# A change to a kernel

A Trainium2 kernel in Tile for eight cores. Each change is traced through the code before it is run; then its result is given, and at the end why.

## The inputs

From the reference program:

~~~python
kernel_name = 'mk_prb_d1_jaxref_r4_d640e3'
~~~

The reference program's inputs, by name, type and shape, before any split over the cores:

~~~text
L0_attn_hidden_states: bfloat16 [16, 512, 256]
L0_attn_up_w: bfloat16 [512, 256]
L0_attn_gate_w: bfloat16 [512, 256]
L0_attn_conv_w: bfloat16 [512, 4]
L0_attn_conv_b: bfloat16 [512]
L0_attn_q_w: bfloat16 [64, 512]
L0_attn_k_w: bfloat16 [64, 512]
L0_attn_g_w: bfloat16 [64, 512]
L0_attn_g_b: bfloat16 [64]
L0_attn_tau_w: bfloat16 [64, 512]
L0_attn_tau_b: bfloat16 [64]
L0_attn_ig_w1: bfloat16 [16, 512]
L0_attn_ig_w2: bfloat16 [512, 16]
L0_attn_ig_b2: bfloat16 [512]
L0_attn_residual_weight: bfloat16 [512]
L0_attn_norm_weight: bfloat16 [512]
L0_attn_down_w: bfloat16 [256, 512]
L0_ffn_w1_w: bfloat16 [1024, 256]
L0_ffn_w1_s: bfloat16 [1024]
L0_ffn_w2_w: bfloat16 [1024, 256]
L0_ffn_w2_s: bfloat16 [1024]
L0_ffn_h1_w: bfloat16 [1024, 1024]
L0_ffn_h1_s: bfloat16 [1024]
L0_ffn_h2_w: bfloat16 [1024, 1024]
L0_ffn_h2_s: bfloat16 [1024]
L0_ffn_w3_w: bfloat16 [256, 1024]
L0_ffn_w3_s: bfloat16 [256]
~~~

## The kernel

This version passes the check below.

~~~python
import numpy as np
import ml_dtypes
from concourse import mybir
from concourse.bass import AP
BF = mybir.dt.bfloat16
F = mybir.dt.float32
U8 = mybir.dt.uint8
AF = mybir.ActivationFunctionType
OP = mybir.AluOpType
ALL8 = ("core_a", "core_b", "hbm")
def input_shard_spec():
    return {
        "L0_attn_hidden_states": (ALL8, None, None),
        "L0_ffn_w1_w": (ALL8, None),
        "L0_ffn_w2_w": (ALL8, None),
        "L0_ffn_h1_w": (ALL8, None),
        "L0_ffn_h2_w": (ALL8, None),
        "L0_ffn_w3_w": (None, ALL8),
    }
LEVELS_FINE = (16, 8, 4, 2, 1)
def _masks():
    m = np.zeros((128, 6, 32), np.uint8)
    j = np.arange(32)[:, None]
    i = np.arange(32)[None, :]
    for n, h in enumerate(LEVELS_FINE):
        ok = (j // (2 * h) == i // (2 * h)) & (j % (2 * h) < h) & (i % (2 * h) >= h)
        m[:, n, :] = np.tile(ok, (4, 1))
    m[:, 5, :] = np.tile(j == i, (4, 1))
    return m
def kernel(tc, ins, outs):
    nc = tc.nc
    V, G, S, T = nc.vector, nc.gpsimd, nc.scalar, nc.tensor
    A = lambda n: ins["L0_attn_" + n]
    W = lambda n: ins["L0_ffn_" + n]
    import contextlib
    with contextlib.ExitStack() as es:
        p = es.enter_context(tc.sbuf_pool(name="main", bufs=1))
        wk = es.enter_context(tc.sbuf_pool(name="work", bufs=2))
        pp = es.enter_context(tc.psum_pool(name="psum", bufs=1))
        def mm():
            return pp.tile([128, 512], F, tag="mm", bufs=6, name="mm")
        def tp(shape, dt):
            return pp.tile(shape, dt, tag="tp", bufs=2, name="tp")
        EN = mybir.EngineType
        es.enter_context(tc.manual_schedule(engines={EN.Activation, EN.DVE, EN.PE, EN.Pool, EN.SP}))
        ident = p.tile([128, 128], BF, name="ident")
        x_sb = p.tile([128, 8, 256], BF, name="x_sb")
        xv = A("hidden_states").rearrange("b (t p) d -> p b t d", p=128)
        w12 = p.tile([128, 2, 256], BF, name="w12")
        upw = p.tile([128, 4, 256], BF, name="upw", tag="sh0")
        h1w = p.tile([128, 1024], BF, name="h1w", tag="sh1")
        qkgt = p.tile([128, 2, 512], BF, name="qkgt", tag="sh2")
        gatew = p.tile([128, 4, 256], BF, name="gatew", tag="downT")
        ig1w = p.tile([16, 512], BF, name="ig1w")
        ig2w = p.tile([128, 4, 16], BF, name="ig2w")
        h2w = p.tile([128, 1024], BF, name="h2w", tag="sh4")
        w3w = p.tile([128, 2, 128], BF, name="w3w")
        downw = p.tile([128, 2, 512], BF, name="downw", tag="sh5")
        cwb = p.tile([128, 4, 4], BF, name="cwb")
        msk = p.tile([128, 6, 32], U8, name="msk")
        NA, NB = 22, 30
        vrowA = p.tile([NA, 128], BF, name="vrowA")
        vrowB = p.tile([NB, 128], BF, name="vrowB")
        off, vsrc = {}, {}
        for vrow, grp in ((vrowA, (("cb", A("conv_b"), 4), ("s1", W("w1_s"), 8), ("s2", W("w2_s"), 8), ("s3", W("w3_s"), 2))),
                          (vrowB, (("sh1", W("h1_s"), 8), ("sh2", W("h2_s"), 8), ("igb", A("ig_b2"), 4),
                                   ("rw", A("residual_weight"), 4), ("nw", A("norm_weight"), 4)))):
            r0 = 0
            for nm, src, n in grp:
                off[nm] = (vrow is vrowB, r0)
                vsrc[nm] = (vrow[r0:r0 + n, :], src.rearrange("(t p) -> t p", p=128))
                r0 += n
        for nm in ("g_b", "tau_b"):
            off[nm] = (True, r0)
            vsrc[nm] = (vrowB[r0:r0 + 1, :].rearrange("o (b k) -> o b k", b=2), A(nm).rearrange("(o b k) -> o b k", o=1, b=1).to_broadcast([1, 2, 64]))
            r0 += 1
        col = lambda nm, i=0: vecs[off[nm][0]][:, off[nm][1] + i:off[nm][1] + i + 1]
        Q, Q2 = nc.sync.dma_start, nc.scalar.dma_start
        Q3 = nc.gpsimd.dma_start
        Q(out=x_sb[:, 0:4, :], in_=xv[:, 0])
        Q2(out=ident[:], in_=nc.inline_tensor(np.eye(128, dtype=ml_dtypes.bfloat16), name="identity_c")[:, :])
        Q(out=w12[:, 0], in_=W("w1_w")[:, :])
        Q2(out=w12[:, 1], in_=W("w2_w")[:, :])
        Q(out=upw[:], in_=A("up_w").rearrange("(t p) i -> p t i", p=128))
        Q(out=x_sb[:, 4:8, :], in_=xv[:, 1])
        Q(out=h1w[:], in_=W("h1_w")[:, :])
        for k in ("s1", "s2", "cb", "s3"):
            Q3(out=vsrc[k][0], in_=vsrc[k][1])
        Q(out=cwb[:], in_=A("conv_w").rearrange("(t p) w -> p t w", p=128))
        Q(out=h2w[:], in_=W("h2_w")[:, :])
        Q(out=w3w[:], in_=W("w3_w").rearrange("(t p) c -> p t c", p=128))
        for n, nm in enumerate(("q_w", "k_w", "g_w", "tau_w")):
            Q(out=qkgt[64 * (n % 2):64 * (n % 2) + 64, n // 2, :], in_=A(nm)[:, :])
        for k in ("sh1", "sh2", "igb", "rw", "nw", "g_b", "tau_b"):
            Q(out=vsrc[k][0], in_=vsrc[k][1])
        Q(out=ig1w[:], in_=A("ig_w1")[:, :])
        Q(out=ig2w[:], in_=A("ig_w2").rearrange("(t p) r -> p t r", p=128))
        Q(out=gatew[:], in_=A("gate_w").rearrange("(t p) i -> p t i", p=128))
        Q(out=downw[:], in_=A("down_w").rearrange("(t p) d -> p t d", p=128))
        Q(out=msk[:], in_=nc.inline_tensor(_masks(), name="level_masks_c")[:, :, :])
        epsc = p.tile([128, 1], F, name="epsc")
        V.memset(epsc[:], 1e-5)
        S.preload_act_table_set("natural_log_exp_and_others")
        mhalf = p.tile([128, 8], F, name="mhalf")
        V.memset(mhalf[:], -0.5)
        lnc = p.tile([128, 1], F, name="lnc")
        V.memset(lnc[:], float(8 * np.log(2.0)))
        ones1 = p.tile([128, 2], BF, name="ones1")
        V.memset(ones1[:], 1.0)
        onesf = p.tile([128, 1], F, name="onesf")
        V.memset(onesf[:], 1.0)
        xT = p.tile([128, 4, 2, 516], BF, name="xT", tag="r2")
        V.memset(xT[:, :, :, 0:4], 0.0)
        ones_bd = p.tile([128, 128], BF, name="ones_bd")
        V.memset(ones_bd[:], 0.0)
        V.memset(ones_bd[0:64, 0:64], 1.0)
        V.memset(ones_bd[64:128, 64:128], 1.0)
        igA = p.tile([128, 4, 32], BF, name="igA")
        V.memset(igA[:], 0.0)
        igB = p.tile([128, 4, 4, 32], BF, name="igB")
        V.memset(igB[:], 0.0)
        fd = p.tile([128, 2, 4, 32], BF, name="fd")
        AT = p.tile([128, 2, 4, 512], BF, name="AT")
        G.memset(fd[:], 0.0)
        for b in range(2):
            base = AT[:, b, 0, 0:128]
            (ps_, pn_), (is_, in_) = base.ap
            G.memset(AP(base.tensor, base.offset, [(ps_, pn_), (640, 4), (is_, in_)]), 0.0)
        st = p.tile([128, 8, 6], F, name="st")
        mv = p.tile([128, 8, 2], F, name="mv")
        rstd = p.tile([128, 8], F, name="rstd")
        xn = p.tile([128, 8, 256], BF, name="xn", tag="sh8")
        xnT = p.tile([128, 2, 1024], BF, name="xnT")
        mA = p.tile([128, 4, 128], BF, name="mA")
        mB = p.tile([128, 8, 128], BF, name="mB", tag="sh6")
        mC = p.tile([128, 10, 128], BF, name="mC", tag="sh7")
        eA = p.tile([128, 8, 4, 128], BF, name="eA", tag="r1")
        eB = p.tile([128, 8, 8, 128], BF, name="eB", tag="r0")
        eC = p.tile([128, 8, 10, 128], BF, name="eC")
        shT = p.tile([128, 4, 2, 512], BF, name="shT")
        sg = p.tile([128, 4, 2, 512], BF, name="sg")
        hA = p.tile([128, 8, 1024], BF, name="hA")
        hB = p.tile([128, 8, 1024], BF, name="hB")
        vecs = [p.tile([128, NA], F, name="vecA"), p.tile([128, NB], F, name="vecB")]
        cw = p.tile([128, 4, 4], F, name="cw")
        gbh = p.tile([128, 5], F, name="gbh")
        def transposed(src, name, idx, eng):
            out = p.tile([128, 2, 512], BF, name=name)
            ps = tp([128, 2, 4, 128], BF)
            for a in range(2):
                for c in range(4):
                    T.transpose(ps[:, a, c, :], idx(src, a, c), ident[:])
            eng(out[:], ps[:].rearrange("p a c d -> p a (c d)"))
            return out
        def stat(t):
            V.bn_stats(st[:, t, :], x_sb[:, t, :])
            V.bn_aggr(mv[:, t, :], st[:, t, :])
        def rstd_of(b):
            sl = slice(4 * b, 4 * b + 4)
            S.activation(rstd[:, sl], mv[:, sl, 1], AF.Ln, bias=epsc[:, 0:1])
            S.activation(rstd[:, sl], rstd[:, sl], AF.Exp, scale=-0.5)
        def vec_of(i, vrow, n):
            ps = tp([128, n], BF)
            T.transpose(ps[:], vrow[:], ident[0:n, 0:n])
            V.tensor_copy(vecs[i][:], ps[:])
        def normed(b):
            for t in range(4 * b, 4 * b + 4):
                V.tensor_scalar(xn[:, t, :], x_sb[:, t, :], mv[:, t, 0:1], rstd[:, t:t + 1], op0=OP.subtract, op1=OP.mult)
        def xnT_of(b):
            ps = tp([128, 2, 4, 128], BF)
            for t in range(4):
                for kt in range(2):
                    T.transpose(ps[:, kt, t, :], xn[:, 4 * b + t, kt * 128:kt * 128 + 128], ident[:])
            S.copy(xnT[:, 0, 512 * b:512 * b + 512], ps[:, 0].rearrange("p t c -> p (t c)"))
            V.tensor_copy(xnT[:, 1, 512 * b:512 * b + 512], ps[:, 1].rearrange("p t c -> p (t c)"))
        def up(t, b, ev):
            ps = mm()
            for kt in range(2):
                T.matmul(ps[:], lhsT=upT[:, kt, t * 128:t * 128 + 128], rhs=xnT[:, kt, b * 512:b * 512 + 512], start=kt == 0, stop=kt == 1)
            ev(xT[:, t, b, 4:516], ps[:])
        def gate(t, b):
            ps = mm()
            for kt in range(2):
                T.matmul(ps[:], lhsT=gateT[:, kt, t * 128:t * 128 + 128], rhs=xnT[:, kt, b * 512:b * 512 + 512], start=kt == 0, stop=kt == 1)
            th = p.tile([128, 512], F, name="th", tag=f"th{(t + b) % 2}")
            S.activation(th[:], ps[:], AF.Tanh, scale=0.5)
            V.scalar_tensor_tensor(sg[:, t, b, :], th[:], 1.0, ps[:], op0=OP.add, op1=OP.mult)
        cvs = {}
        def conv(t):
            E = G if t == 2 else V
            c0 = cvs[t] = wk.tile([128, 2, 512], BF, name=f"c0_{t}", bufs=1)
            c1 = p.tile([128, 2, 512], BF, name="c1", tag="th0" if t != 2 else "th1")
            if t == 2:
                E.tensor_scalar(c0[:], xT[:, t, :, 1:513], cw[:, t, 0:1], col("cb", t), op0=OP.mult, op1=OP.add)
            else:
                S.activation(c0[:], xT[:, t, :, 1:513], AF.Identity, bias=col("cb", t), scale=cw[:, t, 0:1])
            yield
            for j in range(1, 4):
                E.tensor_scalar(c1[:], xT[:, t, :, 1 + j:513 + j], cw[:, t, j:j + 1], 0.0, op0=OP.mult, op1=OP.add)
                yield
                E.tensor_tensor(c0[:], c0[:], c1[:], op=OP.add)
                yield
        def conv_silu(t):
            S.activation(shT[:, t], cvs[t][:], AF.Silu)
        def l1(b, m):
            pa, pb = mm(), mm()
            for w, ps in ((0, pa), (1, pb)):
                for kt in range(2):
                    T.matmul(ps[:], lhsT=eA[:, m, 2 * w + kt, :], rhs=xnT[:, kt, b * 512:b * 512 + 512], start=kt == 0, stop=kt == 1)
            sil = wk.tile([128, 512], BF, name="sil", bufs=3)
            S.activation(sil[:], pa[:], AF.Silu, scale=col("s1", m))
            V.scalar_tensor_tensor(hA[:, m, b * 512:b * 512 + 512], pb[:], col("s2", m), sil[:], op0=OP.mult, op1=OP.mult)
        def take(gen, n):
            for _ in range(n):
                if next(gen, 0) == 0:
                    return
        with tc.collective(replica_groups=[list(range(8))], shared_outs=[eA[:], eB[:], eC[:]], sems=3) as cc:
            def share(i, e, m):
                n = cc.remote_dma_broadcast_einops(e[:], m[:], remote_sem=cc.sems[i], repeat="R p f g -> S p R f g")
                cc.wait_inc(cc.sems[i], n, acquire=[e[:]])
            ps = tp([128, 4, 128], BF)
            for n in range(4):
                T.transpose(ps[:, n, :], w12[:, n // 2, (n % 2) * 128:(n % 2) * 128 + 128], ident[:])
            S.copy(mA[:], ps[:])
            share(0, eA, mA)
            for t in range(4):
                stat(t)
            rstd_of(0)
            stat(4)
            normed(0)
            upT = transposed(upw, "upT", lambda s, a, c: s[:, c, a * 128:a * 128 + 128], S.copy)
            xnT_of(0)
            for t in range(5, 8):
                stat(t)
            up(2, 0, S.copy)
            rstd_of(1)
            normed(1)
            S.preload_act_table_set("silu_and_others")
            up(0, 0, S.copy)
            up(1, 0, S.copy)
            up(3, 0, S.copy)
            vec_of(0, vrowA, NA)
            V.tensor_copy(cw[:], cwb[:])
            xnT_of(1)
            ps = tp([128, 8, 128], BF)
            for n in range(8):
                T.transpose(ps[:, n, :], h1w[:, n * 128:n * 128 + 128], ident[:])
            S.copy(mB[:], ps[:])
            c_ = {t: conv(t) for t in range(4)}
            up(2, 1, V.tensor_copy)
            up(0, 1, V.tensor_copy)
            share(1, eB, mB)
            take(c_[2], 1)
            up(1, 1, S.copy)
            up(3, 1, S.copy)
            take(c_[0], 3)
            l1(0, 0)
            take(c_[0], 2)
            l1(0, 1)
            ps = tp([128, 8, 128], BF)
            for n in range(8):
                T.transpose(ps[:, n, :], h2w[:, n * 128:n * 128 + 128], ident[:])
            S.copy(mC[:, 0:8], ps[:])
            for n in range(2):
                V.tensor_scalar(w3w[:, n, :], w3w[:, n, :], col("s3", n), None, op0=OP.mult)
            ps = tp([128, 2, 128], BF)
            for n in range(2):
                T.transpose(ps[:, n, :], w3w[:, n, :], ident[:])
            S.copy(mC[:, 8:10], ps[:])
            take(c_[0], 2)
            take(c_[1], 1)
            take(c_[2], 2)
            share(2, eC, mC)
            take(c_[2], 4)
        for m in range(2, 8):
            l1(0, m)
            take(c_[1], 1)
            if m == 3:
                conv_silu(0)
            if m == 5:
                wT = transposed(qkgt, "wT", lambda s, a, c: s[:, a, c * 128:c * 128 + 128], S.copy)
        take(c_[3], 1)
        for m in range(8):
            l1(1, m)
            if m < 6:
                take(c_[3], 1)
            if m == 1:
                conv_silu(1)
            if m == 6:
                conv_silu(3)
                vec_of(1, vrowB, NB)
        V.tensor_scalar(gbh[:, 0:1], col("tau_b"), 0.5, None, op0=OP.mult)
        V.tensor_scalar(gbh[:, 1:5], vecs[1][:, off["igb"][1]:off["igb"][1] + 4], 0.5, None, op0=OP.mult)
        conv_silu(2)
        hC = hA
        outb = p.tile([128, 8, 256], BF, name="outb", tag="sh8")
        acc = p.tile([128, 8, 256], F, name="acc")
        queue = []
        def hidden_group(src, dst, e, snm, m, t0, t1):
            def mms():
                ps = mm()
                for k in range(8):
                    T.matmul(ps[:, 0:t1 - t0], lhsT=e[:, m, k, :], rhs=src[:, k, t0:t1], start=k == 0, stop=k == 7)
                return ps
            return mms, lambda ps: S.activation(dst[:, m, t0:t1], ps[:, 0:t1 - t0], AF.Gelu, scale=col(snm, m))
        def final_group(tt):
            def mms():
                ps = mm()
                for k in range(8):
                    T.matmul(ps[:, 0:256], lhsT=hC[:, k, tt * 128:tt * 128 + 128], rhs=eC[:, k, 8:10, :].rearrange("p a c -> p (a c)"), start=k == 0, stop=k == 7)
                return ps
            return mms, lambda ps: V.tensor_add(outb[:, tt, :], ps[:, 0:256], acc[:, tt, :])
        h1_groups = [[hidden_group(hA, hB, eB, "sh1", m, 512 * b, 512 * b + 512) for m in range(8)] for b in range(2)]
        queue += h1_groups[0] + h1_groups[1][:4] + [hidden_group(hB, hC, eC, "sh2", m, 0, 512) for m in range(8)]
        queue_b1 = h1_groups[1][4:]
        held = []
        def ffn(n=1, hold=False):
            for _ in range(min(n, len(queue))):
                mms, ev = queue.pop(0)
                ps = mms()
                held.append((ev, ps))
            if not hold:
                release()
        def release():
            while held:
                ev, ps = held.pop(0)
                ev(ps)
        tau = p.tile([128, 512], F, name="tau", tag="sh0")
        u = p.tile([128, 512], F, name="u", tag="sh1")
        g = p.tile([128, 512], F, name="g", tag="sh3")
        lg = p.tile([128, 512], F, name="lg", tag="sh6")
        gt = p.tile([128, 512], F, name="gt", tag="sh4")
        c = p.tile([128, 512], F, name="c", tag="sh2")
        kf = p.tile([128, 512], F, name="kf", tag="sh7")
        nn = p.tile([128, 512], F, name="nn")
        ksq = p.tile([128, 512], BF, name="ksq")
        qs = p.tile([128, 512], BF, name="qs")
        kn = p.tile([128, 512], BF, name="kn")
        def proj(n):
            ps = mm()
            for kt in (0, 1, 3, 2):
                for b in range(2):
                    T.matmul(ps[64 * b:64 * b + 64, :], lhsT=wT[:, n // 2, kt * 128 + (n % 2) * 64:kt * 128 + (n % 2) * 64 + 64],
                             rhs=shT[:, kt, b, :], start=kt == 0, stop=kt == 2)
            return ps
        pt = proj(3)
        S.activation(tau[:], pt[:], AF.Tanh, bias=gbh[:, 0:1], scale=0.5)
        pg = proj(2)
        V.tensor_scalar(u[:], pg[:], col("g_b"), None, op0=OP.add)
        V.tensor_scalar(tau[:], tau[:], 0.5, 0.5, op0=OP.mult, op1=OP.add)
        S.preload_act_table(AF.Softplus)
        S.activation(g[:], pg[:], AF.Softplus, bias=col("g_b"))
        S.preload_act_table_set("natural_log_exp_and_others")
        pk = proj(1)
        S.square(ksq[:], pk[:])
        V.tensor_copy(kf[:], pk[:])
        pq = proj(0)
        V.tensor_scalar(lg[:], g[:], 2.0 ** -63, None, op0=OP.max)
        V.tensor_mul(gt[:], g[:], tau[:])
        V.tensor_scalar(qs[:], pq[:], 0.5 * 64 ** -0.5, None, op0=OP.mult)
        S.activation(lg[:], lg[:], AF.Ln)
        V.tensor_tensor_scan(c[:], onesf[:].to_broadcast([128, 512]), gt[:], 0.0, op0=OP.mult, op1=OP.add)
        pn = tp([128, 512], F)
        T.matmul(pn[:], lhsT=ones_bd[:], rhs=ksq[:], start=True, stop=True)
        ffn(6, hold=True)
        V.tensor_scalar(nn[:], pn[:], 1e-24, None, op0=OP.max)
        S.activation(nn[:], nn[:], AF.Ln, scale=65536.0)
        nref = p.tile([128, 3], F, name="nref")
        cr = c[:].rearrange("p (n w) -> p n w", w=128)
        V.tensor_scalar(nref[:], cr[:, 0:3, 127], -1.0, None, op0=OP.mult)
        FINE = (64, 32, 16, 8, 4, 2, 1)
        X = {}
        xt_ = p.tile([128, 2, 512], BF, name="x_big")
        X[256], X[128] = xt_[:, 0], xt_[:, 1]
        dd, dpair, xpair = {}, {}, {}
        for i in range(0, 7, 2):
            n = min(2, 7 - i)
            dt_ = wk.tile([128, n, 512], mybir.dt.float16, name=f"d{i}", tag=f"c0_{i // 2}", bufs=1)
            xt_ = p.tile([128, n, 512], BF, name=f"x{i}", **({"tag": ("upT", None, "gateT", None, "wT")[i]} if i < 6 else {}))
            for k in range(n):
                dd[FINE[i + k]], X[FINE[i + k]] = dt_[:, k], xt_[:, k]
            dpair[i], xpair[i] = dt_, xt_
        def split(a, h):
            return a.rearrange("p (n two h) -> p n two h", two=2, h=h)
        def diff(h, E):
            cv, dv = split(c[:], h), split(dd[h], h)
            ref = cv[:, :, 0, h - 1:h].to_broadcast([128, 256 // h, h])
            E.tensor_tensor(dv[:, :, 0, :], cv[:, :, 0, :], ref, op=OP.subtract)
            E.tensor_tensor(dv[:, :, 1, :], ref, cv[:, :, 1, :], op=OP.subtract)
        for h in (4, 2, 1, 8):
            diff(h, G)
        for h in (64, 32, 16):
            diff(h, V)
        V.tensor_tensor(lg[:], lg[:], u[:], op=OP.min)
        V.tensor_mul(lg[:], lg[:], tau[:])
        V.scalar_tensor_tensor(lg[:], nn[:], -0.5, lg[:], op0=OP.mult, op1=OP.add)
        pos = lambda h, n, r: (X[h][:, 2 * h * n:2 * h * n + h], X[h][:, 2 * h * n + h:2 * h * n + 2 * h], nref[:, r:r + 1], cr[:, r, 127:128])
        for h, n, r in ((256, 0, 1), (128, 0, 0), (128, 1, 2)):
            k_, q_, nr, rf = pos(h, n, r)
            o = 2 * h * n
            S.activation(k_, c[:, o:o + h], AF.Exp, bias=nr)
            S.activation(q_, c[:, o + h:o + 2 * h], AF.Exp, bias=rf, scale=-1.0)
        S.activation(xpair[0][:], dpair[0][:], AF.Exp)
        S.activation(lg[:], lg[:], AF.Exp, bias=lnc[:, 0:1])
        V.tensor_mul(kn[:], kf[:], lg[:])
        S.activation(X[16], dd[16], AF.Exp)
        S.activation(xpair[4][:], dpair[4][:], AF.Exp)
        S.activation(xpair[6][:], dpair[6][:], AF.Exp)
        S.activation(X[8], dd[8], AF.Exp)
        S.preload_act_table(AF.Gelu)
        def scale_x(h):
            xv_ = split(X[h], h)
            V.tensor_mul(xv_[:, :, 0, :], xv_[:, :, 0, :], split(kn[:], h)[:, :, 0, :])
            V.tensor_mul(xv_[:, :, 1, :], xv_[:, :, 1, :], split(qs[:], h)[:, :, 1, :])
        vtok = p.tile([128, 8, 512], BF, name="vtok")
        vT = p.tile([128, 4, 2, 512], BF, name="vT", tag="vx")
        zs = []
        def z_of(b):
            ps = tp([128, 512], F)
            for g_ in range(4):
                T.matmul(ps[32 * g_:32 * g_ + 32, :], lhsT=igA[:, g_, :], rhs=xT[:, g_, b, 4:516], start=True, stop=True, tile_position=(0, 32 * g_))
            z = wk.tile([128, 512], BF, name="z")
            V.tensor_copy(z[:], ps[:])
            zs.append(z)
        def value(t):
            for b in range(2):
                ps = mm()
                T.matmul(ps[:], lhsT=ig2T[:, t * 128:t * 128 + 128], rhs=zs[b][:], start=True, stop=True)
                th = p.tile([128, 512], F, name="th", tag=f"th{(t + b) % 2}")
                S.activation(th[:], ps[:], AF.Tanh, bias=gbh[:, 1 + t:2 + t], scale=0.5)
                V.scalar_tensor_tensor(vT[:, t, b, :], th[:], 1.0, xT[:, t, b, 4:516], op0=OP.add, op1=OP.mult)
        def vtok_of(b, tt):
            ps = tp([128, 2, 4, 128], BF)
            for d in range(2):
                for t in range(4):
                    T.transpose(ps[:, d, t, :], vT[:, t, b, (tt + d) * 128:(tt + d) * 128 + 128], ident[:])
            S.copy(vtok[:, 4 * b + tt:4 * b + tt + 2, :], ps[:].rearrange("p d t c -> p d (t c)"))
        def lv():
            return [tp([128, 512], F) for _ in range(2)]
        def score256():
            ps = lv()
            x_ = X[256]
            for J in range(2):
                for b in range(2):
                    T.matmul(ps[b][:, J * 256:J * 256 + 256], lhsT=x_[64 * b:64 * b + 64, J * 128:J * 128 + 128], rhs=x_[64 * b:64 * b + 64, 256:512], start=True, stop=True)
            for b in range(2):
                V.tensor_copy(AT[:, b, 0:2, 256:512], ps[b][:].rearrange("p (j i) -> p j i", j=2))
        def score128():
            ps = lv()
            x_ = X[128]
            for n in range(2):
                for b in range(2):
                    T.matmul(ps[b][:, n * 128:n * 128 + 128], lhsT=x_[64 * b:64 * b + 64, n * 256:n * 256 + 128],
                             rhs=x_[64 * b:64 * b + 64, n * 256 + 128:n * 256 + 256], start=True, stop=True)
            for b in range(2):
                base = AT[:, b, 0, 128:256]
                (ps_, pn_), (is_, in_) = base.ap
                V.tensor_copy(AP(base.tensor, base.offset, [(ps_, pn_), (1280, 2), (is_, in_)]), ps[b][:, 0:256].rearrange("p (j i) -> p j i", j=2))
        def dview(p0, p1, c0, w, b):
            base = AT[p0:p1, b, 0, c0:c0 + w]
            (ps_, pn_), (is_, in_) = base.ap
            return AP(base.tensor, base.offset, [(ps_, pn_), (640, 4), (is_, in_)])
        def fine(ps, o, L, R):
            for n in range(16):
                for b in range(2):
                    sl = slice(64 * b, 64 * b + 64)
                    po = 32 * (n % 4)
                    T.matmul(ps[b][po:po + 32, o + (n // 4) * 32:o + (n // 4) * 32 + 32], lhsT=L[sl, n * 32:n * 32 + 32],
                             rhs=R[sl, n * 32:n * 32 + 32], start=True, stop=True, tile_position=(64 * b, po))
        def fine_out(ps, o, n):
            for b in range(2):
                V.copy_predicated(fd[:, b], msk[:, n:n + 1, :].to_broadcast([128, 4, 32]),
                                  ps[b][:, o:o + 128].rearrange("p (j i) -> p j i", j=4))
        def score_mid():
            ps = lv()
            for n in range(4):
                for b in range(2):
                    sl = slice(64 * b, 64 * b + 64)
                    T.matmul(ps[b][0:64, n * 64:n * 64 + 64], lhsT=X[64][sl, n * 128:n * 128 + 64], rhs=X[64][sl, n * 128 + 64:n * 128 + 128], start=True, stop=True)
            for n in range(8):
                for b in range(2):
                    sl = slice(64 * b, 64 * b + 64)
                    po = 64 * (n % 2)
                    T.matmul(ps[b][po:po + 32, 256 + (n // 2) * 32:256 + (n // 2) * 32 + 32], lhsT=X[32][sl, n * 64:n * 64 + 32],
                             rhs=X[32][sl, n * 64 + 32:n * 64 + 64], start=True, stop=True, tile_position=(64 * b, po))
            fine(ps, 384, X[16], X[16])
            for b in range(2):
                V.tensor_copy(dview(0, 64, 64, 64, b), ps[b][0:64, 0:256].rearrange("p (j i) -> p j i", j=4))
                for gq in range(2):
                    V.tensor_copy(dview(64 * gq, 64 * gq + 32, 64 * gq + 32, 32, b), ps[b][64 * gq:64 * gq + 32, 256:384].rearrange("p (j i) -> p j i", j=4))
            fine_out(ps, 384, 0)
        def score_fine():
            ps = lv()
            for n, h in enumerate((8, 4, 2, 1)):
                fine(ps, 128 * n, X[h], X[h])
            for n in range(4):
                fine_out(ps, 128 * n, n + 1)
        def score_diag():
            ps = lv()
            fine(ps, 0, kn, qs)
            fine_out(ps, 0, 5)
            for gq in range(4):
                for b in range(2):
                    V.tensor_copy(dview(32 * gq, 32 * gq + 32, 32 * gq, 32, b), fd[32 * gq:32 * gq + 32, b])
        xg = p.tile([128, 4, 2, 512], BF, name="xg", tag="vx")
        rms = p.tile([128, 8], F, name="rms")
        downT = p.tile([128, 4, 256], BF, name="downT")
        xsqs = {}
        def down_weights():
            ps = tp([128, 4, 2, 128], BF)
            for c_i in range(4):
                for hh in range(2):
                    T.transpose(ps[:, c_i, hh, :], downw[:, hh, c_i * 128:c_i * 128 + 128], ident[:])
            for c_i in range(4):
                V.tensor_scalar(downT[:, c_i, :], ps[:, c_i].rearrange("p h d -> p (h d)"), col("nw", c_i), None, op0=OP.mult)
        def attend(b, t):
            ps = mm()
            for J in range(4):
                T.matmul(ps[:, J * 128:512], lhsT=vtok[:, 4 * b + J, t * 128:t * 128 + 128], rhs=AT[:, b, J, J * 128:512], start=J == 0, stop=J == 3)
            og = wk.tile([128, 512], BF, name="og")
            V.scalar_tensor_tensor(og[:], shT[:, t, b, :], col("rw", t), ps[:], op0=OP.mult, op1=OP.add)
            V.tensor_mul(xg[:, t, b, :], og[:], sg[:, t, b, :])
            xsqs[b, t] = wk.tile([128, 512], BF, name=f"xsq{t}", bufs=1)
            V.tensor_mul(xsqs[b, t][:], xg[:, t, b, :], xg[:, t, b, :])
        def rms_of(b):
            ps = tp([128, 4], F)
            for tt in range(4):
                for t in range(4):
                    T.matmul(ps[:, tt:tt + 1], lhsT=xsqs[b, t][:, tt * 128:tt * 128 + 128], rhs=ones1[:, 0:1], start=t == 0, stop=t == 3)
            sl = slice(4 * b, 4 * b + 4)
            V.tensor_scalar(rms[:, sl], ps[:], 1.0 / 512, 4e-5, op0=OP.mult, op1=OP.add)
            G.tensor_tensor(rms[:, sl], rms[:, sl], mhalf[:, 0:4], op=OP.pow)
        def down(b, tt):
            ps = tp([128, 256], F)
            for t in range(4):
                T.matmul(ps[:], lhsT=xg[:, t, b, tt * 128:tt * 128 + 128], rhs=downT[:, t, :], start=t == 0, stop=t == 3)
            i = 4 * b + tt
            V.scalar_tensor_tensor(acc[:, i, :], ps[:], rms[:, i:i + 1], x_sb[:, i, :], op0=OP.mult, op1=OP.add)
        def ig_weights():
            V.tensor_copy(igB[:, :, :, 0:16], ig2w[:].unsqueeze(2).to_broadcast([128, 4, 4, 16]))
            ps = tp([128, 4, 16], BF)
            for c_i in range(4):
                T.transpose(ps[:, c_i, :], ig1w[:, c_i * 128:c_i * 128 + 128], ident[0:16, 0:16])
            S.copy(igA[:, :, 0:16], ps[:])
            out = p.tile([128, 512], BF, name="ig2T", tag="mA")
            ps = tp([128, 4, 128], BF)
            for c_i in range(4):
                T.transpose(ps[:, c_i, :], igB[:, c_i].rearrange("p g r -> p (g r)"), ident[:])
            S.copy(out[:], ps[:].rearrange("p c d -> p (c d)"))
            return out
        scale_x(256)
        scale_x(128)
        release()
        ig2T = ig_weights()
        ffn()
        score256()
        for h in (64, 32, 16):
            scale_x(h)
        z_of(0)
        z_of(1)
        ffn()
        score128()
        value(0)
        ffn()
        score_mid()
        value(1)
        ffn()
        for h in (8, 4, 2, 1):
            scale_x(h)
        value(2)
        ffn()
        score_fine()
        value(3)
        ffn()
        score_diag()
        gateT = transposed(gatew, "gateT", lambda s, a, c: s[:, c, a * 128:a * 128 + 128], S.copy)
        ffn()
        gate(0, 0)
        vtok_of(0, 0)
        vtok_of(0, 2)
        ffn()
        gate(1, 0)
        attend(0, 0)
        ffn()
        gate(2, 0)
        attend(0, 1)
        ffn()
        gate(3, 0)
        attend(0, 2)
        down_weights()
        ffn()
        attend(0, 3)
        vtok_of(1, 0)
        vtok_of(1, 2)
        ffn()
        rms_of(0)
        gate(0, 1)
        ffn()
        for tt in range(4):
            down(0, tt)
        gate(1, 1)
        ffn(40)
        gath = [p.tile([128, 8, n, 256], BF, name=f"gath{i}", tag=f"r{i}") for i, n in enumerate((4, 2, 2))]
        ov = outs[0].rearrange("(r b) (t p) d -> p r b t d", p=128, b=2)
        h2 = [hidden_group(hB, hC, eC, "sh2", m, 512 + 256 * h, 768 + 256 * h) for h in range(2) for m in range(8)]
        fin = [final_group(tt) for tt in range(8)]
        with tc.collective(replica_groups=[list(range(8))], shared_outs=[g_[:] for g_ in gath], sems=4) as cc:
            def send(i, dst, t0, t1):
                n = cc.remote_dma_broadcast_einops(dst, outb[:, t0:t1, :], remote_sem=cc.sems[i], repeat="R p f g -> S p R f g")
                cc.wait_inc(cc.sems[i], n, acquire=[dst])
                for tt in range(t0, t1):
                    nc.sync.dma_start(out=ov[:, :, tt // 4, tt % 4, :], in_=dst[:, :, tt - t0, :])
            def run(groups):
                for mms, ev in groups:
                    ev(mms())
            run(queue_b1[0:1])
            run(fin[0:4])
            send(0, gath[0][:], 0, 4)
            gate(2, 1)
            attend(1, 0)
            run(queue_b1[1:2])
            gate(3, 1)
            attend(1, 1)
            run(queue_b1[2:3])
            attend(1, 2)
            run(queue_b1[3:4])
            attend(1, 3)
            run(h2[0:2])
            rms_of(1)
            run(h2[2:4])
            for tt in range(4):
                down(1, tt)
            run(h2[4:9])
            run(fin[4:6])
            send(1, gath[1][:], 4, 6)
            run(h2[9:16])
            run(fin[6:7])
            send(2, gath[2][:, :, 0:1, :], 6, 7)
            run(fin[7:8])
            send(3, gath[2][:, :, 1:2, :], 7, 8)
~~~

## The check

Each version is built for the chip and then run in the instruction-level simulator with its race detector on. The run must end, and the outputs must be finite and agree with the reference within bounds. A version can fail by a data race, a semaphore race, a deadlock, NaN or inf, wrong values, a read of memory that it has not written, or a refusal by the build. The simulator fills memory that was never written with NaN and refuses most reads of bytes that still belong to an earlier tile. Tile gives a tile its slot at its first write; tiles of one tag take their slots in the order in which the code first writes them, while other ready work may be reordered; a deadlock over slots is found when the kernel is built.

## Change 1, to the kernel above

~~~diff
--- before.py
+++ after.py
@@ -87,12 +87,12 @@
         for k in ("s1", "s2", "cb", "s3"):
             Q3(out=vsrc[k][0], in_=vsrc[k][1])
         Q(out=cwb[:], in_=A("conv_w").rearrange("(t p) w -> p t w", p=128))
+        for k in ("sh1", "sh2", "igb", "rw", "nw", "g_b", "tau_b"):
+            Q(out=vsrc[k][0], in_=vsrc[k][1])
         Q(out=h2w[:], in_=W("h2_w")[:, :])
         Q(out=w3w[:], in_=W("w3_w").rearrange("(t p) c -> p t c", p=128))
         for n, nm in enumerate(("q_w", "k_w", "g_w", "tau_w")):
             Q(out=qkgt[64 * (n % 2):64 * (n % 2) + 64, n // 2, :], in_=A(nm)[:, :])
-        for k in ("sh1", "sh2", "igb", "rw", "nw", "g_b", "tau_b"):
-            Q(out=vsrc[k][0], in_=vsrc[k][1])
         Q(out=ig1w[:], in_=A("ig_w1")[:, :])
         Q(out=ig2w[:], in_=A("ig_w2").rearrange("(t p) r -> p t r", p=128))
         Q(out=gatew[:], in_=A("gate_w").rearrange("(t p) i -> p t i", p=128))
@@ -166,13 +166,12 @@
         def normed(b):
             for t in range(4 * b, 4 * b + 4):
                 V.tensor_scalar(xn[:, t, :], x_sb[:, t, :], mv[:, t, 0:1], rstd[:, t:t + 1], op0=OP.subtract, op1=OP.mult)
-        def xnT_of(b):
-            ps = tp([128, 2, 4, 128], BF)
-            for t in range(4):
-                for kt in range(2):
-                    T.transpose(ps[:, kt, t, :], xn[:, 4 * b + t, kt * 128:kt * 128 + 128], ident[:])
-            S.copy(xnT[:, 0, 512 * b:512 * b + 512], ps[:, 0].rearrange("p t c -> p (t c)"))
-            V.tensor_copy(xnT[:, 1, 512 * b:512 * b + 512], ps[:, 1].rearrange("p t c -> p (t c)"))
+        def xnT_of(b, e0, e1):
+            for kt, e in ((0, e0), (1, e1)):
+                ps = tp([128, 4, 128], BF)
+                for t in range(4):
+                    T.transpose(ps[:, t, :], xn[:, 4 * b + t, kt * 128:kt * 128 + 128], ident[:])
+                e(xnT[:, kt, 512 * b:512 * b + 512], ps[:].rearrange("p t c -> p (t c)"))
         def up(t, b, ev):
             ps = mm()
             for kt in range(2):
@@ -186,19 +185,20 @@
             S.activation(th[:], ps[:], AF.Tanh, scale=0.5)
             V.scalar_tensor_tensor(sg[:, t, b, :], th[:], 1.0, ps[:], op0=OP.add, op1=OP.mult)
         cvs = {}
-        def conv(t):
-            E = G if t == 2 else V
-            c0 = cvs[t] = wk.tile([128, 2, 512], BF, name=f"c0_{t}", bufs=1)
-            c1 = p.tile([128, 2, 512], BF, name="c1", tag="th0" if t != 2 else "th1")
-            if t == 2:
-                E.tensor_scalar(c0[:], xT[:, t, :, 1:513], cw[:, t, 0:1], col("cb", t), op0=OP.mult, op1=OP.add)
+        def conv(t, E, b0=0, b1=2):
+            if t not in cvs:
+                cvs[t] = wk.tile([128, 2, 512], BF, name=f"c0_{t}", bufs=1)
+            c0 = cvs[t][:, b0:b1]
+            c1 = p.tile([128, b1 - b0, 512], BF, name="c1", tag="th0" if E is V else "th1")
+            if E is G:
+                E.tensor_scalar(c0, xT[:, t, b0:b1, 1:513], cw[:, t, 0:1], col("cb", t), op0=OP.mult, op1=OP.add)
             else:
-                S.activation(c0[:], xT[:, t, :, 1:513], AF.Identity, bias=col("cb", t), scale=cw[:, t, 0:1])
+                S.activation(c0, xT[:, t, b0:b1, 1:513], AF.Identity, bias=col("cb", t), scale=cw[:, t, 0:1])
             yield
             for j in range(1, 4):
-                E.tensor_scalar(c1[:], xT[:, t, :, 1 + j:513 + j], cw[:, t, j:j + 1], 0.0, op0=OP.mult, op1=OP.add)
+                E.tensor_scalar(c1[:], xT[:, t, b0:b1, 1 + j:513 + j], cw[:, t, j:j + 1], 0.0, op0=OP.mult, op1=OP.add)
                 yield
-                E.tensor_tensor(c0[:], c0[:], c1[:], op=OP.add)
+                E.tensor_tensor(c0, c0, c1[:], op=OP.add)
                 yield
         def conv_silu(t):
             S.activation(shT[:, t], cvs[t][:], AF.Silu)
@@ -228,35 +228,36 @@
             rstd_of(0)
             stat(4)
             normed(0)
+            stat(5)
+            stat(6)
             upT = transposed(upw, "upT", lambda s, a, c: s[:, c, a * 128:a * 128 + 128], S.copy)
-            xnT_of(0)
-            for t in range(5, 8):
-                stat(t)
+            xnT_of(0, S.copy, V.tensor_copy)
+            stat(7)
             up(2, 0, S.copy)
             rstd_of(1)
             normed(1)
-            S.preload_act_table_set("silu_and_others")
             up(0, 0, S.copy)
             up(1, 0, S.copy)
             up(3, 0, S.copy)
             vec_of(0, vrowA, NA)
             V.tensor_copy(cw[:], cwb[:])
-            xnT_of(1)
             ps = tp([128, 8, 128], BF)
             for n in range(8):
                 T.transpose(ps[:, n, :], h1w[:, n * 128:n * 128 + 128], ident[:])
             S.copy(mB[:], ps[:])
-            c_ = {t: conv(t) for t in range(4)}
+            share(1, eB, mB)
+            S.preload_act_table_set("silu_and_others")
+            xnT_of(1, V.tensor_copy, V.tensor_copy)
+            cA, cB, cC = conv(2, G), conv(0, V), conv(1, V)
             up(2, 1, V.tensor_copy)
+            take(cA, 2)
             up(0, 1, V.tensor_copy)
-            share(1, eB, mB)
-            take(c_[2], 1)
+            l1(0, 0)
             up(1, 1, S.copy)
             up(3, 1, S.copy)
-            take(c_[0], 3)
-            l1(0, 0)
-            take(c_[0], 2)
             l1(0, 1)
+            take(cB, 3)
+            l1(0, 2)
             ps = tp([128, 8, 128], BF)
             for n in range(8):
                 T.transpose(ps[:, n, :], h2w[:, n * 128:n * 128 + 128], ident[:])
@@ -267,31 +268,34 @@
             for n in range(2):
                 T.transpose(ps[:, n, :], w3w[:, n, :], ident[:])
             S.copy(mC[:, 8:10], ps[:])
-            take(c_[0], 2)
-            take(c_[1], 1)
-            take(c_[2], 2)
             share(2, eC, mC)
-            take(c_[2], 4)
-        for m in range(2, 8):
+            take(cA, 5)
+        cD, cE = conv(3, G, 1, 2), conv(3, V, 0, 1)
+        take(cD, 7)
+        for m in range(3, 8):
             l1(0, m)
-            take(c_[1], 1)
-            if m == 3:
-                conv_silu(0)
+            if m < 7:
+                take(cB, 1)
             if m == 5:
-                wT = transposed(qkgt, "wT", lambda s, a, c: s[:, a, c * 128:c * 128 + 128], S.copy)
-        take(c_[3], 1)
+                take(cC, 1)
         for m in range(8):
             l1(1, m)
             if m < 6:
-                take(c_[3], 1)
+                take(cC, 1)
             if m == 1:
-                conv_silu(1)
+                conv_silu(0)
+            if m == 4:
+                wT = transposed(qkgt, "wT", lambda s, a, c: s[:, a, c * 128:c * 128 + 128], S.copy)
             if m == 6:
-                conv_silu(3)
+                take(cE, 1)
                 vec_of(1, vrowB, NB)
         V.tensor_scalar(gbh[:, 0:1], col("tau_b"), 0.5, None, op0=OP.mult)
         V.tensor_scalar(gbh[:, 1:5], vecs[1][:, off["igb"][1]:off["igb"][1] + 4], 0.5, None, op0=OP.mult)
+        take(cE, 6)
+        conv_silu(1)
         conv_silu(2)
+        conv_silu(3)
+        S.preload_act_table(AF.Gelu)
         hC = hA
         outb = p.tile([128, 8, 256], BF, name="outb", tag="sh8")
         acc = p.tile([128, 8, 256], F, name="acc")
@@ -310,17 +314,41 @@
                     T.matmul(ps[:, 0:256], lhsT=hC[:, k, tt * 128:tt * 128 + 128], rhs=eC[:, k, 8:10, :].rearrange("p a c -> p (a c)"), start=k == 0, stop=k == 7)
                 return ps
             return mms, lambda ps: V.tensor_add(outb[:, tt, :], ps[:, 0:256], acc[:, tt, :])
-        h1_groups = [[hidden_group(hA, hB, eB, "sh1", m, 512 * b, 512 * b + 512) for m in range(8)] for b in range(2)]
-        queue += h1_groups[0] + h1_groups[1][:4] + [hidden_group(hB, hC, eC, "sh2", m, 0, 512) for m in range(8)]
-        queue_b1 = h1_groups[1][4:]
+        gath = [p.tile([128, 8, n, 256], BF, name=f"gath{i}", tag=f"r{i}") for i, n in enumerate((4, 2, 2))]
+        ov = outs[0].rearrange("(r b) (t p) d -> p r b t d", p=128, b=2)
+        ccs = []
+        def send(i, dst, t0, t1):
+            if not ccs:
+                ccs.append(es.enter_context(tc.collective(replica_groups=[list(range(8))], shared_outs=[g_[:] for g_ in gath], sems=4)))
+            cc = ccs[0]
+            n = cc.remote_dma_broadcast_einops(dst, outb[:, t0:t1, :], remote_sem=cc.sems[i], repeat="R p f g -> S p R f g")
+            cc.wait_inc(cc.sems[i], n, acquire=[dst])
+            for tt in range(t0, t1):
+                nc.sync.dma_start(out=ov[:, :, tt // 4, tt % 4, :], in_=dst[:, :, tt - t0, :])
+        def sender(group, *a):
+            mms, ev = group
+            def ev2(ps):
+                ev(ps)
+                send(*a)
+            return mms, ev2
+        def h1g(b, m):
+            return hidden_group(hA, hB, eB, "sh1", m, 512 * b, 512 * b + 512)
+        def h2g(m, t0, t1):
+            return hidden_group(hB, hC, eC, "sh2", m, t0, t1)
+        queue += [h1g(0, m) for m in range(8)] + [h1g(1, m) for m in range(4)] + [h2g(m, 0, 512) for m in range(8)]
+        queue += [final_group(0), final_group(1), final_group(2), sender(final_group(3), 0, gath[0][:], 0, 4)]
+        queue += [h1g(1, m) for m in range(4, 8)] + [h2g(m, 512, 768) for m in range(8)] + [h2g(0, 768, 1024)]
+        queue += [final_group(4), sender(final_group(5), 1, gath[1][:], 4, 6)]
+        queue += [h2g(m, 768, 1024) for m in range(1, 8)]
+        queue += [sender(final_group(6), 2, gath[2][:, :, 0:1, :], 6, 7), sender(final_group(7), 3, gath[2][:, :, 1:2, :], 7, 8)]
         held = []
         def ffn(n=1, hold=False):
             for _ in range(min(n, len(queue))):
                 mms, ev = queue.pop(0)
                 ps = mms()
                 held.append((ev, ps))
-            if not hold:
-                release()
+                if not hold:
+                    release()
         def release():
             while held:
                 ev, ps = held.pop(0)
@@ -343,31 +371,36 @@
                     T.matmul(ps[64 * b:64 * b + 64, :], lhsT=wT[:, n // 2, kt * 128 + (n % 2) * 64:kt * 128 + (n % 2) * 64 + 64],
                              rhs=shT[:, kt, b, :], start=kt == 0, stop=kt == 2)
             return ps
+        ffn(2, hold=True)
+        pk = proj(1)
         pt = proj(3)
+        release()
+        V.tensor_copy(kf[:], pk[:])
+        S.square(ksq[:], pk[:])
         S.activation(tau[:], pt[:], AF.Tanh, bias=gbh[:, 0:1], scale=0.5)
+        S.preload_act_table(AF.Softplus)
         pg = proj(2)
-        V.tensor_scalar(u[:], pg[:], col("g_b"), None, op0=OP.add)
-        V.tensor_scalar(tau[:], tau[:], 0.5, 0.5, op0=OP.mult, op1=OP.add)
-        S.preload_act_table(AF.Softplus)
         S.activation(g[:], pg[:], AF.Softplus, bias=col("g_b"))
         S.preload_act_table_set("natural_log_exp_and_others")
-        pk = proj(1)
-        S.square(ksq[:], pk[:])
-        V.tensor_copy(kf[:], pk[:])
+        V.tensor_scalar(u[:], pg[:], col("g_b"), None, op0=OP.add)
+        pn = tp([128, 512], F)
+        T.matmul(pn[:], lhsT=ones_bd[:], rhs=ksq[:], start=True, stop=True)
         pq = proj(0)
+        V.tensor_scalar(tau[:], tau[:], 0.5, 0.5, op0=OP.mult, op1=OP.add)
+        V.tensor_scalar(nn[:], pn[:], 1e-24, None, op0=OP.max)
         V.tensor_scalar(lg[:], g[:], 2.0 ** -63, None, op0=OP.max)
         V.tensor_mul(gt[:], g[:], tau[:])
-        V.tensor_scalar(qs[:], pq[:], 0.5 * 64 ** -0.5, None, op0=OP.mult)
+        V.tensor_tensor_scan(c[:], onesf[:].to_broadcast([128, 512]), gt[:], 0.0, op0=OP.mult, op1=OP.add)
+        S.activation(nn[:], nn[:], AF.Ln, scale=65536.0)
         S.activation(lg[:], lg[:], AF.Ln)
-        V.tensor_tensor_scan(c[:], onesf[:].to_broadcast([128, 512]), gt[:], 0.0, op0=OP.mult, op1=OP.add)
-        pn = tp([128, 512], F)
-        T.matmul(pn[:], lhsT=ones_bd[:], rhs=ksq[:], start=True, stop=True)
         ffn(6, hold=True)
-        V.tensor_scalar(nn[:], pn[:], 1e-24, None, op0=OP.max)
-        S.activation(nn[:], nn[:], AF.Ln, scale=65536.0)
         nref = p.tile([128, 3], F, name="nref")
         cr = c[:].rearrange("p (n w) -> p n w", w=128)
         V.tensor_scalar(nref[:], cr[:, 0:3, 127], -1.0, None, op0=OP.mult)
+        V.tensor_tensor(lg[:], lg[:], u[:], op=OP.min)
+        V.tensor_mul(lg[:], lg[:], tau[:])
+        V.scalar_tensor_tensor(lg[:], nn[:], -0.5, lg[:], op0=OP.mult, op1=OP.add)
+        V.tensor_scalar(qs[:], pq[:], 0.5 * 64 ** -0.5, None, op0=OP.mult)
         FINE = (64, 32, 16, 8, 4, 2, 1)
         X = {}
         xt_ = p.tile([128, 2, 512], BF, name="x_big")
@@ -387,26 +420,22 @@
             ref = cv[:, :, 0, h - 1:h].to_broadcast([128, 256 // h, h])
             E.tensor_tensor(dv[:, :, 0, :], cv[:, :, 0, :], ref, op=OP.subtract)
             E.tensor_tensor(dv[:, :, 1, :], ref, cv[:, :, 1, :], op=OP.subtract)
-        for h in (4, 2, 1, 8):
+        for h in (16, 8, 4, 2, 1):
             diff(h, G)
-        for h in (64, 32, 16):
+        for h in (64, 32):
             diff(h, V)
-        V.tensor_tensor(lg[:], lg[:], u[:], op=OP.min)
-        V.tensor_mul(lg[:], lg[:], tau[:])
-        V.scalar_tensor_tensor(lg[:], nn[:], -0.5, lg[:], op0=OP.mult, op1=OP.add)
         pos = lambda h, n, r: (X[h][:, 2 * h * n:2 * h * n + h], X[h][:, 2 * h * n + h:2 * h * n + 2 * h], nref[:, r:r + 1], cr[:, r, 127:128])
         for h, n, r in ((256, 0, 1), (128, 0, 0), (128, 1, 2)):
             k_, q_, nr, rf = pos(h, n, r)
             o = 2 * h * n
             S.activation(k_, c[:, o:o + h], AF.Exp, bias=nr)
             S.activation(q_, c[:, o + h:o + 2 * h], AF.Exp, bias=rf, scale=-1.0)
-        S.activation(xpair[0][:], dpair[0][:], AF.Exp)
         S.activation(lg[:], lg[:], AF.Exp, bias=lnc[:, 0:1])
         V.tensor_mul(kn[:], kf[:], lg[:])
-        S.activation(X[16], dd[16], AF.Exp)
+        S.activation(xpair[0][:], dpair[0][:], AF.Exp)
+        S.activation(xpair[2][:], dpair[2][:], AF.Exp)
         S.activation(xpair[4][:], dpair[4][:], AF.Exp)
         S.activation(xpair[6][:], dpair[6][:], AF.Exp)
-        S.activation(X[8], dd[8], AF.Exp)
         S.preload_act_table(AF.Gelu)
         def scale_x(h):
             xv_ = split(X[h], h)
@@ -571,70 +600,43 @@
         ffn()
         score_fine()
         value(3)
+        gateT = transposed(gatew, "gateT", lambda s, a, c: s[:, c, a * 128:a * 128 + 128], S.copy)
         ffn()
         score_diag()
-        gateT = transposed(gatew, "gateT", lambda s, a, c: s[:, c, a * 128:a * 128 + 128], S.copy)
-        ffn()
         gate(0, 0)
         vtok_of(0, 0)
         vtok_of(0, 2)
         ffn()
         gate(1, 0)
-        attend(0, 0)
-        ffn()
-        gate(2, 0)
-        attend(0, 1)
-        ffn()
-        gate(3, 0)
-        attend(0, 2)
-        down_weights()
-        ffn()
-        attend(0, 3)
         vtok_of(1, 0)
         vtok_of(1, 2)
         ffn()
+        attend(0, 0)
+        gate(2, 0)
+        ffn()
+        attend(0, 1)
+        gate(3, 0)
+        down_weights()
+        ffn()
+        attend(0, 2)
+        attend(0, 3)
+        ffn()
+        gate(0, 1)
         rms_of(0)
-        gate(0, 1)
-        ffn()
+        while len(queue) > 26:
+            ffn()
         for tt in range(4):
             down(0, tt)
-        gate(1, 1)
-        ffn(40)
-        gath = [p.tile([128, 8, n, 256], BF, name=f"gath{i}", tag=f"r{i}") for i, n in enumerate((4, 2, 2))]
-        ov = outs[0].rearrange("(r b) (t p) d -> p r b t d", p=128, b=2)
-        h2 = [hidden_group(hB, hC, eC, "sh2", m, 512 + 256 * h, 768 + 256 * h) for h in range(2) for m in range(8)]
-        fin = [final_group(tt) for tt in range(8)]
-        with tc.collective(replica_groups=[list(range(8))], shared_outs=[g_[:] for g_ in gath], sems=4) as cc:
-            def send(i, dst, t0, t1):
-                n = cc.remote_dma_broadcast_einops(dst, outb[:, t0:t1, :], remote_sem=cc.sems[i], repeat="R p f g -> S p R f g")
-                cc.wait_inc(cc.sems[i], n, acquire=[dst])
-                for tt in range(t0, t1):
-                    nc.sync.dma_start(out=ov[:, :, tt // 4, tt % 4, :], in_=dst[:, :, tt - t0, :])
-            def run(groups):
-                for mms, ev in groups:
-                    ev(mms())
-            run(queue_b1[0:1])
-            run(fin[0:4])
-            send(0, gath[0][:], 0, 4)
-            gate(2, 1)
-            attend(1, 0)
-            run(queue_b1[1:2])
-            gate(3, 1)
-            attend(1, 1)
-            run(queue_b1[2:3])
-            attend(1, 2)
-            run(queue_b1[3:4])
-            attend(1, 3)
-            run(h2[0:2])
-            rms_of(1)
-            run(h2[2:4])
-            for tt in range(4):
-                down(1, tt)
-            run(h2[4:9])
-            run(fin[4:6])
-            send(1, gath[1][:], 4, 6)
-            run(h2[9:16])
-            run(fin[6:7])
-            send(2, gath[2][:, :, 0:1, :], 6, 7)
-            run(fin[7:8])
-            send(3, gath[2][:, :, 1:2, :], 7, 8)
+        ffn(2)
+        for t in range(4):
+            attend(1, t)
+            if t < 3:
+                gate(t + 1, 1)
+            ffn()
+        ffn()
+        rms_of(1)
+        ffn()
+        for tt in range(4):
+            down(1, tt)
+            ffn()
+        ffn(99)
~~~

### Trace

1. Hunks in the diff's order.
 - The seven `vrowB` loads move ahead of `h2w` on the SP queue.
 - `xnT_of(b, e0, e1)` uses two `tp` tiles of [128,4,128] instead of one of [128,2,4,128].
 - `conv(t, E, b0, b1)` can cover half the batches. `c1` takes tag `th0` on Vector and `th1` on Pool.
 - The collective body and the code after it are reordered: `share(1)` is earlier, conv 3 is split into `cD` and `cE`, and `wT` and the silus move.
 - `gath`, `send` and the second collective move into the queue through `sender`. The queue now holds every FFN and final group.
 - `ffn` releases inside its loop.
 - The projection is reordered, and the read of `pq` now follows `ffn(6, hold=True)`.
 - diff 16 goes to Pool, and the exps are by pair.
 - The tail becomes one chain of `ffn()` calls with `while len(queue) > 26`.

2. Loads. `vrowA` and `vrowB` have no shared tag, and the moved DMAs write only `vrowB`. `vec_of(1, vrowB, NB)` reads it much later. Tile adds the wait, so the move changes timing only.

3. `xnT_of`. Each tp tile is 1 KiB per partition and fits a bank. T fills four blocks and one engine copies them out to `xnT[:, kt, ...]`. Both kt are written before `up(t, b)` reads them: `xnT_of(1, ...)` stands before `up(2, 1, ...)` and `l1(0, 0)` needs only b=0.

4. conv trips. `cA` (t=2, Pool) takes 2+5=7 steps. `cB` (t=0) takes 3, then one each at m=3,4,5,6, which makes 7. `cC` (t=1) takes one at m=5, then six at m=0..5 of the second loop, which makes 7. `cD` takes 7 and `cE` 1+6. All four tiles are therefore complete before `conv_silu(0)` at m=1 and before the three late silus.
 Does `th0` hold two tiles at once? `c1` of `cC` is first written by its second step, at m=0 of the second loop, after `cB` ended at m=6. `cE` writes its `c1` after `cC` ended. On `th1`, `cA` ends before `cD` begins.
 `cvs[3]` is made by `cD` at its first `next`. `cE` finds it and writes the other half `[:, 0:1]`, so `conv_silu(3)` reads two written halves.

5. Projection slots. Tag `mm` has six slots. `ffn(2, hold=True)` holds two, `pk` and `pt` make four, and `release()` frees two. Later `pq` is live while `ffn(6, hold=True)` writes six more, so the sixth must wait for `pq`'s reader, `V.tensor_scalar(qs[:], pq[:], ...)`.
 Is that a cycle? The Vector work ahead of `qs` needs `pn`, `g`, `u`, `tau` and the two Ln results. All come from T work issued before the six groups, and none from the sixth group. T stalls and Vector reaches `qs`. No cycle.

6. Exps. `xpair[2]` holds X[16] and X[8]. Both diffs run on Pool before it and fill both halves of `dd[16]` and `dd[8]`. Pool reads `c` in SBUF, so no PSUM operand reaches Pool.

7. Tags `gateT`, `vx`. `gateT` takes the slot of `xpair[2]`; X[8] is last read in `score_fine()`, which stands before it. `vT` is last read by `vtok_of(1, 2)`, now before `attend(0, 0)` first writes `xg`. This closes more simply than the older order.

8. The queue, counted. h1g(0, 0..7) are entries 0–7. h1g(1, 0..3) are 8–11. h2g(0..7, 0, 512) are 12–19. final_group 0..3 are 20–23. h1g(1, 4..7) are 24–27. h2g(0..7, 512, 768) are 28–35. h2g(0, 768, 1024) is 36. final 4 and 5 are 37–38. h2g(1..7) are 39–45. final 6 and 7 are 46–47. The total is 48.

9. Pops, counted. `ffn(2, hold=True)` and `ffn(6, hold=True)` pop 8. The single `ffn()` calls follow `ig_weights`, `z_of(1)`, `value(0)`, `value(1)`, `value(2)`, the `gateT` line, `vtok_of(0, 2)`, `vtok_of(1, 2)`, `gate(2, 0)`, `down_weights()` and `attend(0, 3)`: 11 pops. Altogether 19 are popped, entries 0–18, and 29 remain.
 Then come `gate(0, 1)`, `rms_of(0)` and `while len(queue) > 26: ffn()`. The trips see 29, 28 and 27, so three entries are popped: 19, 20 and 21. Entry 19 is h2g(7, 0, 512). Entries 20 and 21 are `final_group(0)` and `final_group(1)`.

10. What do those two read? Their eviction is `V.tensor_add(outb[:, tt, :], ps[:, 0:256], acc[:, tt, :])`, run at once because `ffn()` is called without `hold`. The only writer of `acc` is `down`: `V.scalar_tensor_tensor(acc[:, i, :], ...)`. The first `down(0, tt)` stands after the while loop. Does anything fill `acc` earlier? The tile is `p.tile([128, 8, 256], F, name="acc")` with no memset and no shared tag.
 So `acc[:, 0, :]` and `acc[:, 1, :]` are read before any instruction has written them. The dependency tracker cannot place a later write ahead of this read; it makes `down(0, 0)` wait after the read instead. Moreover `acc` has no slot at all yet, since its slot comes at the first write, and the first write is later in the same Vector stream.

11. Could the count be off by two, so that finals start at 22? The lists have 8, 4 and 8 entries ahead of the finals, which is 20, and a length of 26 means 22 popped. The following `ffn(2)` pops entries 22 and 23, final 2 and the sender of final 3. That agrees: two finals fall before `down(0, ...)`.

12. The later finals, briefly. After `ffn(2)`, 24 are popped. The four attends give 28, the two around `rms_of(1)` give 30, and the four downs give 34. final 4 is entry 37, after all `down(1, tt)`. `gath[0]` shares `r0` with `eB`, which entries 24–27 still read after send 0. Pool may stand waiting until entry 27's matmuls are done, and those need no later Pool work: `rms_of(1)` follows entry 28. No cycle is visible, though the collective's ready rules are not printed.

13. Weighing. The read of `acc` by `final_group(0)` is certain on every schedule and comes before any send. It is a read of bytes never written: refused as such, or NaN carried into `outb` if the run goes on. The forecast is a failure by a read of unwritten memory. A build complaint about the slotless tile, or NaN, is the lesser alternative.

Verdict before the run: it reads memory that it has not written, or goes out of bounds (chance of passing: 3 in 100).

### Result

The version read memory that it had not written, or went out of bounds.

~~~text
concourse.bass_interp.WorkerFailure: Worker process crashed during simulation: 1 (exit code 1), 3 (exit code 1), 4 (exit code 1), 5 (exit code 1), 6 (exit code 1), 7 (exit code 1), 8 (exit code 1)
Worker 1 raised RuntimeError: Attempt to read data for sbuf tensor acc_547 (id: 80) accessed memory that's uninitialized
(The other workers' errors are in this exception's `raised`, and on stderr.)
~~~

## Trying a fix

Steps 9 and 10 found it: `acc_547` in the message is the tile `acc`, read by entries 20 and 21, final groups 0 and 1, before `down(0, tt)` writes it. The loop must stop at 28 entries, and `ffn(4)` then takes finals 0 to 3.

~~~diff
--- before.py
+++ after.py
@@ -624,9 +624,9 @@
         gate(0, 1)
         rms_of(0)
-        while len(queue) > 26:
+        while len(queue) > 28:
             ffn()
         for tt in range(4):
             down(0, tt)
-        ffn(2)
+        ffn(4)
         for t in range(4):
             attend(1, t)
~~~

Nineteen entries are popped before the loop, so only entry 19 goes in it, and all four finals of batch 0 follow their `down`. `ffn(4)` restores 24 popped, so entries 24 to 27 still precede `rms_of(1)`, and finals 4 to 7 still follow every `down(1, tt)`. The main risk is the lazily opened collective, whose `gath[0]` waits for `eB`; the path past the crash has not been shown to run. A pass is likely. Chance of passing: 88 in 100.

The patched version passed the check.

The run confirms that the order of `down` and the finals was the fault and that the path past the crash is clean in the simulator; the patched version was not run on a chip. The patch cures the fault and gives up only the early start of finals 0 and 1. "must stop at 28 entries" is too strong: a higher bound closes the read too. The need for `ffn(4)` is not proven.

## Why change 1 failed

The rule is that an entry's matmuls and its eviction may each be traced only after the calls that write what they read. An entry held with `hold=True` may be popped earlier if only its eviction reads the buffer. It follows from the code: `down` alone writes `acc`, and `ffn()` without `hold` runs the eviction at once. Before the change the queue held no final groups, and `run(fin[0:4])` stood after the `down(0, tt)` loop.

A chip would be harmed too (not run): nothing writes `acc` first, so leftover SBUF bytes replace the down projection and residual for blocks 0 and 1, and `send(0, ...)` broadcasts them.

The trace in hindsight. The forecast was right. Steps 8 to 10 decided it, and their counts hold.

Step 4 is false in "All four tiles are therefore complete before `conv_silu(0)` at m=1": `cC` still takes steps up to m=5 and `cE` starts at m=6. Only tile 0, finished by `cB`, is needed there, and the other three silus come after `take(cE, 6)`.

Step 12's "Pool may stand waiting" is a guess: `wait_inc` holds no engine by default, and the issuer of the broadcast is not printed. The patched version passed with the same order of pops from entry 24 on, so no cycle stood there.

The first result settles step 13's doubt: the build accepted the kernel, and the simulator refused the read before any NaN reached an output.

To carry over. When work moves into a queue that is drained by a length test, count the pops up to each producer. Check that no read of a buffer by an entry (here the eviction of `final_group` reading `acc`) is traced before the call that writes those bytes.
